# A change to a kernel

A Trainium2 kernel in Tile for eight cores. Each change is traced through the code before it is run; then its result is given, and at the end why.

## The reference

~~~python
import numpy as np
import jax
import jax.numpy as jnp
def _softmax(x, axis=-1):
    return jax.nn.softmax(x, axis=axis)
def _gelu(x):
    return jax.nn.gelu(x, approximate=True)
def _silu(x):
    return jax.nn.silu(x)
def _sigmoid(x):
    return jax.nn.sigmoid(x)
def _layernorm(x, axis=-1, eps=1e-05):
    m = jnp.mean(x, axis=axis, keepdims=True)
    v = jnp.var(x, axis=axis, keepdims=True)
    return (x - m) / jnp.sqrt(v + eps)
def _scatter_add(tgt, idx, src, axis=0):
    return tgt.at[idx].add(src)
def _segment_sum(src, seg, n):
    return jax.ops.segment_sum(src, seg, n)
kernel_name = 'mk_conv_seq_d2_conv_nchw256_r2_9fb0ec'
def setup_float32(seed: int=0):
    np.random.seed(seed)
    _w = jnp.asarray
    def _rec_inputs():
        import jax
        import jax.numpy as jnp
        _gk = jax.random.key(0)
        x = 7.22e-05 + 1 * jax.random.normal(jax.random.fold_in(_gk, 1), (8, 128, 32, 32), jnp.float32)
        return x
    x = _rec_inputs()
    def _L0_conv_setup():
        import jax, jax.numpy as jnp
        import numpy as np
        C = 128
        C_BAR = C // 8
        key = jax.random.key(0)
        ks = jax.random.split(key, 8)
        B, H, W = (8, 32, 32)
        s = lambda fan_in: 1.0 / np.sqrt(fan_in)
        x = jax.random.normal(ks[0], (B, C, H, W), dtype=jnp.float32)
        Wf = jax.random.normal(ks[1], (C_BAR, C), dtype=jnp.float32) * s(C)
        bf = jax.random.normal(ks[2], (C_BAR,), dtype=jnp.float32) * 0.01
        Wg = jax.random.normal(ks[3], (C_BAR, C), dtype=jnp.float32) * s(C)
        bg = jax.random.normal(ks[4], (C_BAR,), dtype=jnp.float32) * 0.01
        Wh = jax.random.normal(ks[5], (C, C), dtype=jnp.float32) * s(C)
        bh = jax.random.normal(ks[6], (C,), dtype=jnp.float32) * 0.01
        gamma = jnp.full((1,), 0.5, dtype=jnp.float32)
        return {'x': x, 'Wf': Wf, 'bf': bf, 'Wg': Wg, 'bg': bg, 'Wh': Wh, 'bh': bh, 'gamma': gamma}
    _L0_conv_all = _L0_conv_setup()
    _L0_conv_in = {k: v for k, v in _L0_conv_all.items() if k in ('Wf', 'bf', 'Wg', 'bg', 'Wh', 'bh', 'gamma')}
    del _L0_conv_all
    def _L1_conv_setup():
        import jax, jax.numpy as jnp
        import numpy as np
        NUM_GROUPS = 32
        NUM_FEATURES = 128
        EPS = 1e-05
        key = jax.random.key(0)
        x = jax.random.normal(key, (32, NUM_FEATURES, 32, 32), dtype=jnp.float32)
        gamma = jnp.ones((NUM_FEATURES,), jnp.float32)
        beta = jnp.zeros((NUM_FEATURES,), jnp.float32)
        return {'x': x, 'gamma': gamma, 'beta': beta}
    _L1_conv_all = _L1_conv_setup()
    _L1_conv_in = {k: v for k, v in _L1_conv_all.items() if k in ('gamma', 'beta')}
    del _L1_conv_all
    return {'x': x, 'L0_conv_Wf': _L0_conv_in['Wf'], 'L0_conv_bf': _L0_conv_in['bf'], 'L0_conv_Wg': _L0_conv_in['Wg'], 'L0_conv_bg': _L0_conv_in['bg'], 'L0_conv_Wh': _L0_conv_in['Wh'], 'L0_conv_bh': _L0_conv_in['bh'], 'L0_conv_gamma': _L0_conv_in['gamma'], 'L1_conv_gamma': _L1_conv_in['gamma'], 'L1_conv_beta': _L1_conv_in['beta']}
def reference_float32(x, L0_conv_Wf, L0_conv_bf, L0_conv_Wg, L0_conv_bg, L0_conv_Wh, L0_conv_bh, L0_conv_gamma, L1_conv_gamma, L1_conv_beta):
    import jax
    import jax.numpy as jnp
    def _L0_conv_ref(x, Wf, bf, Wg, bg, Wh, bh, gamma):
        import jax, jax.numpy as jnp
        import numpy as np
        C = 128
        C_BAR = C // 8
        B, Cc, H, W = x.shape
        N = H * W
        xf = x.reshape(B, Cc, N)
        x_f = jnp.einsum('oc,bcn->bon', Wf, xf) + bf[None, :, None]
        x_g = jnp.einsum('oc,bcn->bon', Wg, xf) + bg[None, :, None]
        x_h = jnp.einsum('oc,bcn->bon', Wh, xf) + bh[None, :, None]
        s = jnp.einsum('bci,bcj->bij', x_f, x_g)
        beta = jax.nn.softmax(s, axis=-1)
        o = jnp.einsum('bci,bij->bcj', x_h, beta).reshape(B, Cc, H, W)
        return x + gamma[0] * o
    def _L1_conv_ref(x, gamma, beta):
        import jax, jax.numpy as jnp
        import numpy as np
        NUM_GROUPS = 32
        NUM_FEATURES = 128
        EPS = 1e-05
        B, C, H, W = x.shape
        k = NUM_FEATURES // NUM_GROUPS
        x_flat = x.reshape(B, C, H * W)
        nrm = jnp.linalg.norm(x_flat, axis=2, keepdims=True)
        x_n = x_flat / jnp.maximum(nrm, 1e-12)
        cos = jnp.einsum('bcn,bdn->cd', x_n, x_n) / B
        _, idx = jax.lax.top_k(-jnp.abs(cos).T, k)
        s = x.sum(axis=(2, 3))
        sq = (x * x).sum(axis=(2, 3))
        gs = s + s[:, idx[:, 1:]].sum(axis=-1)
        gsq = sq + sq[:, idx[:, 1:]].sum(axis=-1)
        N = k * H * W
        mean = gs / N
        var = gsq / N - mean * mean
        inv = jax.lax.rsqrt(var + EPS)
        x_hat = (x - mean[:, :, None, None]) * inv[:, :, None, None]
        return gamma[None, :, None, None] * x_hat + beta[None, :, None, None]
    def _gn(v, G=32, eps=1e-05):
        B_, C_, H_, W_ = v.shape
        g = v.reshape(B_, G, C_ // G, H_, W_)
        m = jnp.mean(g, axis=(2, 3, 4), keepdims=True)
        s = jnp.var(g, axis=(2, 3, 4), keepdims=True)
        return ((g - m) / jnp.sqrt(s + eps)).reshape(v.shape)
    def _ln_c(v, eps=1e-06):
        m = jnp.mean(v, axis=1, keepdims=True)
        s = jnp.var(v, axis=1, keepdims=True)
        return (v - m) / jnp.sqrt(s + eps)
    def _ln_t(v, eps=1e-05):
        m = jnp.mean(v, axis=-1, keepdims=True)
        s = jnp.var(v, axis=-1, keepdims=True)
        return (v - m) / jnp.sqrt(s + eps)
    def _to_tokens(v):
        B_, C_, H_, W_ = v.shape
        return v.reshape(B_, C_, H_ * W_).transpose(0, 2, 1)
    def _from_tokens(t, like):
        B_, C_, H_, W_ = like.shape
        return t.transpose(0, 2, 1).reshape(B_, C_, H_, W_)
    x = _L0_conv_ref(x, L0_conv_Wf, L0_conv_bf, L0_conv_Wg, L0_conv_bg, L0_conv_Wh, L0_conv_bh, L0_conv_gamma)
    x = _L1_conv_ref(x, L1_conv_gamma, L1_conv_beta)
    return x
_drawn_inputs = setup_float32
def setup_float32(seed=0):
    import zlib
    import numpy as np
    out = dict(_drawn_inputs(seed))
    spreads = {'L1_conv_gamma': (1.0, 0.2), 'L1_conv_beta': (0.0, 0.1)}
    factors = {'L0_conv_bf': 5.102, 'L0_conv_bg': 8.0, 'L0_conv_bh': 3.777}
    for name, (base, spread) in spreads.items():
        noise = np.random.default_rng([zlib.crc32(name.encode()), seed]).standard_normal(out[name].shape)
        drawn = base * np.exp(spread * noise) if base else spread * noise
        out[name] = jnp.asarray(drawn.astype(out[name].dtype))
    for name, factor in factors.items():
        out[name] = (out[name] * factor).astype(out[name].dtype)
    return out
def setup_inputs():
    return {k: jnp.asarray(v).astype(jnp.bfloat16) for k, v in setup_float32(0).items()}
def reference(**inputs):
    out = reference_float32(**{k: v.astype(jnp.float32) for k, v in inputs.items()})
    return jax.tree.map(lambda v: v.astype(jnp.bfloat16), out)
~~~

## The kernel

This version passes the check below.

~~~python
from concourse import mybir
from concourse.masks import make_identity
F32 = mybir.dt.float32
BF16 = mybir.dt.bfloat16
F16 = mybir.dt.float16
ALU = mybir.AluOpType
AF = mybir.ActivationFunctionType
AX = mybir.AxisListType
NB, C, N = 8, 128, 1024
CB = 16
NCH = 8
GROUPS = [list(range(8))]
def input_shard_spec():
    return {"x": (("core_a", "core_b", "hbm"), None, None, None)}
def kernel(tc, ins, outs):
    nc = tc.nc
    out = outs[0]
    x = ins["x"][0].rearrange("c h w -> c (h w)")
    outv = out.rearrange("b c h w -> c b (h w)")
    with (
        tc.sbuf_pool(name="const", bufs=1) as cp,
        tc.sbuf_pool(name="work", bufs=1) as wp,
        tc.sbuf_pool(name="p", bufs=3) as pp,
        tc.sbuf_pool(name="small", bufs=3) as sp,
    ):
        x_sb = wp.tile([C, N], BF16, name="x_sb")
        wf = cp.tile([CB, C], BF16, name="wf")
        wg = cp.tile([CB, C], BF16, name="wg")
        wh = cp.tile([C, C], BF16, name="wh")
        bf = cp.tile([CB, 1], BF16, name="bf")
        bh = cp.tile([1, C], BF16, name="bh")
        gam = cp.tile([C, 1], BF16, name="gam")
        g1 = cp.tile([C, 1], BF16, name="g1")
        b1 = cp.tile([C, 1], BF16, name="b1")
        nc.sync.dma_start(out=x_sb[:, 0:512], in_=x[:, 0:512])
        nc.scalar.dma_start(out=wf[:], in_=ins["L0_conv_Wf"][:, :])
        nc.scalar.dma_start(out=wg[:], in_=ins["L0_conv_Wg"][:, :])
        nc.sync.dma_start(out=x_sb[:, 512:1024], in_=x[:, 512:1024])
        nc.scalar.dma_start(out=wh[:], in_=ins["L0_conv_Wh"][:, :])
        nc.gpsimd.dma_start(out=bf[:], in_=ins["L0_conv_bf"][:].unsqueeze(1))
        nc.gpsimd.dma_start(out=bh[:], in_=ins["L0_conv_bh"][:].unsqueeze(0))
        nc.gpsimd.dma_start(out=gam[:], in_=ins["L0_conv_gamma"][:].unsqueeze(0).to_broadcast([C, 1]))
        nc.gpsimd.dma_start(out=g1[:], in_=ins["L1_conv_gamma"][:].unsqueeze(1))
        nc.gpsimd.dma_start(out=b1[:], in_=ins["L1_conv_beta"][:].unsqueeze(1))
        gamf = cp.tile([C, 1], F32, name="gamf")
        nc.vector.tensor_copy(out=gamf[:], in_=gam[:])
        ident = cp.tile([C, C], BF16, name="ident")
        make_identity(nc, ident[:])
        ident16 = cp.tile([C, C], F16, name="ident16")
        nc.vector.tensor_copy(out=ident16[:], in_=ident[:])
        identf = cp.tile([C, C], F32, name="identf")
        nc.vector.tensor_copy(out=identf[:], in_=ident[:])
        iota3 = cp.tile([C, 3, C], F32, name="iota3")
        nc.gpsimd.iota(iota3[:], pattern=[[0, 3], [1, C]], base=0, channel_multiplier=0, allow_small_or_imprecise_dtypes=True)
        ones = cp.tile([1, C], BF16, name="ones")
        nc.vector.memset(ones[:], 1.0)
        half = cp.tile([C, 1], F32, name="half")
        nc.gpsimd.memset(half[:], -0.5)
        eps = cp.tile([C, 1], F32, name="eps")
        nc.gpsimd.memset(eps[:], 1e-5)
        yT = wp.tile([C, NCH, C + 1], BF16, name="yT")
        nc.gpsimd.memset(yT[:, :, C : C + 1], 1.0)
        y_all = wp.tile([C, NB, N], BF16, name="y_all")
        cs_all = wp.tile([C, NB, 66], F32, name="cs_all")
        A = cp.tile([C, C], BF16, name="A")
        bv = cp.tile([C, 1], F32, name="bv")
        whT = cp.tile([C, C], BF16, name="whT")
        v = wp.tile([C, N], BF16, name="v")
        hT = wp.tile([C, NCH, C], F32, name="hT")
        y_bf = wp.tile([C, N], BF16, name="y_bf")
        with (
            tc.psum_pool(name="ps_y", bufs=1) as psy,
            tc.psum_pool(name="ps_s", bufs=3) as pss,
        ):
            pre = pss.tile([C, 1024], F32, name="s")
            nc.tensor.matmul(pre[:, 0:C], lhsT=wf[:], rhs=wg[:], start=True, stop=True)
            nc.tensor.matmul(pre[:, 512 : 512 + 1], lhsT=wg[:], rhs=bf[:], start=True, stop=True)
            nc.vector.tensor_copy(out=A[:], in_=pre[:, 0:C])
            nc.vector.tensor_copy(out=bv[:], in_=pre[:, 512:513])
            pre2 = pss.tile([C, 2048], BF16, name="s")
            nc.tensor.transpose(pre2[:, 0:C], wh[:], ident[:])
            nc.vector.tensor_copy(out=whT[:], in_=pre2[:, 0:C])
            vp = pss.tile([C, 1024], F32, name="s")
            for h in range(2):
                sl = slice(h * 512, h * 512 + 512)
                nc.tensor.matmul(vp[:, sl], lhsT=A[:], rhs=x_sb[:, sl], start=True, stop=True)
            nc.vector.tensor_scalar(out=v[:, 0:512], in0=vp[:, 0:512], scalar1=bv[:, 0:1], scalar2=None, op0=ALU.add)
            nc.scalar.activation(v[:, 512:1024], vp[:, 512:1024], AF.Identity, bias=bv[:, 0:1])
            y_ps = psy.tile([C, N], F32, name="y_ps")
            for h in range(2):
                sl = slice(h * 512, h * 512 + 512)
                nc.tensor.matmul(y_ps[:, sl], lhsT=ident[:], rhs=x_sb[:, sl], start=True, stop=False)
            def scores(i):
                s = pss.tile([C, 1024], F32, name="s")
                for h in range(2):
                    sl = slice(h * 512, h * 512 + 512)
                    nc.tensor.matmul(s[:, sl], lhsT=v[:, i * 128 : i * 128 + 128], rhs=x_sb[:, sl], start=True, stop=True)
                return s
            s_cur = scores(0)
            hp = pss.tile([C, 1024], F32, name="s")
            for i in range(NCH):
                o = hp[:, i * 128 : i * 128 + 128]
                nc.tensor.matmul(o, lhsT=ones[:], rhs=bh[:], start=True, stop=False, skip_group_check=True)
                nc.tensor.matmul(o, lhsT=x_sb[:, i * 128 : i * 128 + 128], rhs=whT[:], start=False, stop=True, skip_group_check=True)
            nc.scalar.activation(hT[:].rearrange("p a b -> p (a b)"), hp[:], AF.Copy, scale=gamf[:, 0:1])
            for i in range(NCH):
                s_next = scores(i + 1) if i + 1 < NCH else None
                nm = sp.tile([C, 1], F32, name="nm")
                nc.vector.tensor_reduce(out=nm[:], in_=s_cur[:], axis=AX.X, op=ALU.max, negate=True)
                P = pp.tile([C, N], BF16, name="P")
                rs = sp.tile([C, 1], F32, name="rs")
                nc.scalar.activation(P[:], s_cur[:], AF.Exp, bias=nm[:, 0:1], accum_out=rs[:])
                rr = sp.tile([C, 1], F32, name="rr")
                nc.vector.reciprocal(rr[:], rs[:])
                hn = sp.tile([C, C], BF16, name="hn")
                nc.vector.tensor_scalar(out=hn[:], in0=hT[:, i, :], scalar1=rr[:, 0:1], scalar2=None, op0=ALU.mult)
                for h in range(2):
                    sl = slice(h * 512, h * 512 + 512)
                    nc.tensor.matmul(y_ps[:, sl], lhsT=hn[:], rhs=P[:, sl], start=False, stop=(i == NCH - 1))
                s_cur = s_next
            nc.vector.tensor_copy(out=y_bf[:, 0:512], in_=y_ps[:, 0:512])
            nc.scalar.copy(y_bf[:, 512:1024], y_ps[:, 512:1024])
        with (
            tc.psum_pool(name="ps_t", bufs=2) as pst,
            tc.psum_pool(name="ps_g", bufs=1) as psg,
        ):
            for q in range(2):
                tp = pst.tile([C, 4, C], BF16, name="tp")
                for k in range(4):
                    j = q * 4 + k
                    nc.tensor.transpose(tp[:, k, :], y_bf[:, j * 128 : j * 128 + 128], ident[:])
                if q == 0:
                    nc.vector.tensor_copy(out=yT[:, 0:4, 0:C], in_=tp[:])
                else:
                    nc.scalar.copy(yT[:, 4:8, 0:C], tp[:])
            G = psg.tile([C, C + 1], F32, name="G")
            for j in range(NCH):
                nc.tensor.matmul(G[:], lhsT=yT[:, j, 0:C], rhs=yT[:, j, :], start=(j == 0), stop=(j == NCH - 1))
            cs = wp.tile([C, 66], F32, name="cs")
            Gs = wp.tile([C, C], F32, name="Gs")
            junk = wp.tile([C, C], F32, name="junk")
            sq = wp.tile([C, 1], F32, name="sq")
            nc.scalar.copy(cs[:, 64:65], G[:, C : C + 1])
            nc.vector.scalar_tensor_tensor(out=junk[:], in0=G[:, 0:C], scalar=1.0, in1=identf[:], op0=ALU.mult, op1=ALU.mult, accum_out=cs[:, 65:66])
            nc.scalar.copy(Gs[:], G[:, 0:C])
            nc.gpsimd.tensor_scalar(out=sq[:], in0=cs[:, 65:66], scalar1=1e-24, scalar2=None, op0=ALU.max)
            r = wp.tile([C, 1], F32, name="r")
            nc.gpsimd.tensor_tensor(out=r[:], in0=sq[:], in1=half[:], op=ALU.pow)
            D = wp.tile([C, C], F32, name="D")
            nc.vector.tensor_scalar(out=D[:], in0=identf[:], scalar1=r[:, 0:1], scalar2=None, op0=ALU.mult)
            GD = psg.tile([C, C], F32, name="GD")
            nc.tensor.matmul(GD[:], lhsT=Gs[:], rhs=D[:], start=True, stop=True)
            nc.vector.tensor_scalar(out=cs[:, 0:64].bitcast(F16), in0=GD[:], scalar1=r[:, 0:1], scalar2=None, op0=ALU.mult)
            with tc.collective(replica_groups=GROUPS, shared_outs=[cs_all[:], y_all[:]], sems=2) as cc:
                i1 = cc.remote_dma_broadcast_einops(cs_all[:], cs[:], remote_sem=cc.sems[0], repeat="R p f -> S p R f")
                i2 = cc.remote_dma_broadcast_einops(y_all[:], y_bf[:], remote_sem=cc.sems[1], repeat="R p f -> S p R f")
                cc.wait_inc(cc.sems[0], i1, acquire=[cs_all[:]])
                cc.wait_inc(cc.sems[1], i2, acquire=[y_all[:]])
            CC = psg.tile([C, C], F32, name="CC")
            for b in range(NB):
                nc.tensor.matmul(CC[:], lhsT=ident16[:], rhs=cs_all[:, b, 0:64].bitcast(F16), start=(b == 0), stop=(b == NB - 1))
            na = wp.tile([C, C], F32, name="na")
            nc.vector.tensor_scalar(out=na[:].bitcast(mybir.dt.int32), in0=CC[:].bitcast(mybir.dt.int32), scalar1=-2147483648, scalar2=None, op0=ALU.bitwise_or)
            m8 = wp.tile([C, 8], F32, name="m8")
            nc.vector.max(out=m8[:], in_=na[:])
            ix = wp.tile([C, 8], mybir.dt.uint32, name="ix")
            nc.vector.max_index(out=ix[:], in_max=m8[:], in_values=na[:])
            ixf = wp.tile([C, 8], F32, name="ixf")
            nc.vector.tensor_copy(out=ixf[:], in_=ix[:])
            oh = wp.tile([C, 3, C], BF16, name="oh")
            nc.vector.tensor_tensor(out=oh[:], in0=iota3[:], in1=ixf[:, 1:4].unsqueeze(2).to_broadcast([C, 3, C]), op=ALU.is_equal)
            MT = psg.tile([C, C], F32, name="MT")
            nc.tensor.matmul(MT[:], lhsT=ident[:], rhs=ident[:], start=True, stop=False)
            for k in range(3):
                nc.tensor.matmul(MT[:], lhsT=oh[:, k, :], rhs=ident[:], start=False, stop=(k == 2))
            MTs = wp.tile([C, C], F32, name="MTs")
            nc.vector.tensor_scalar(out=MTs[:], in0=MT[:], scalar1=1.0 / 4096.0, scalar2=None, op0=ALU.mult)
            gs = psg.tile([C, 2, NB], F32, name="gs")
            nc.tensor.matmul(gs[:], lhsT=MTs[:], rhs=cs_all[:, :, 64:66].rearrange("p b t -> p t b"), start=True, stop=True)
            mean = wp.tile([C, NB], F32, name="mean")
            msq = wp.tile([C, NB], F32, name="msq")
            var = wp.tile([C, NB], F32, name="var")
            a = wp.tile([C, NB], F32, name="a")
            d = wp.tile([C, NB], F32, name="d")
            nc.scalar.activation(msq[:], gs[:, 0, :], AF.Square)
            nc.vector.tensor_copy(out=mean[:], in_=gs[:, 0, :])
            nc.vector.tensor_tensor(out=var[:], in0=gs[:, 1, :], in1=msq[:], op=ALU.subtract)
            nc.scalar.activation(var[:], var[:], AF.Sqrt, bias=eps[:, 0:1])
            nc.vector.reciprocal(a[:], var[:])
            nc.vector.tensor_scalar(out=a[:], in0=a[:], scalar1=g1[:, 0:1], scalar2=None, op0=ALU.mult)
            nc.vector.scalar_tensor_tensor(out=d[:], in0=mean[:], scalar=-1.0, in1=a[:], op0=ALU.mult, op1=ALU.mult)
            nc.vector.tensor_scalar(out=d[:], in0=d[:], scalar1=b1[:, 0:1], scalar2=None, op0=ALU.add)
            o_sb = wp.tile([C, NB, N], BF16, name="o_sb")
            for b in range(NB):
                nc.vector.tensor_scalar(out=o_sb[:, b, :], in0=y_all[:, b, :], scalar1=a[:, b : b + 1], scalar2=d[:, b : b + 1], op0=ALU.mult, op1=ALU.add)
                eng = nc.sync if b % 2 == 0 else nc.scalar
                eng.dma_start(out=outv[:, b, :], in_=o_sb[:, b, :])
~~~

## The check

Each version is built for the chip and then run in the instruction-level simulator with its race detector on. The run must end, and the outputs must be finite and agree with the reference within bounds. A version can fail by a data race, a semaphore race, a deadlock, NaN or inf, wrong values, a read of memory that it has not written, or a refusal by the build. The simulator fills memory that was never written with NaN and refuses most reads of bytes that still belong to an earlier tile. Tile gives a tile its slot at its first write; tiles of one tag take their slots in the order in which the code first writes them, while other ready work may be reordered; a deadlock over slots is found when the kernel is built.

## Change 1, to the kernel above

~~~diff
--- before.py
+++ after.py
@@ -1,8 +1,12 @@
 from concourse import mybir
 from concourse.masks import make_identity
+from concourse.libnrt import ArmIdentity
+from concourse.kernels.custom_comms.operand import get_peer_info
 F32 = mybir.dt.float32
 BF16 = mybir.dt.bfloat16
 F16 = mybir.dt.float16
+I32 = mybir.dt.int32
+U32 = mybir.dt.uint32
 ALU = mybir.AluOpType
 AF = mybir.ActivationFunctionType
 AX = mybir.AxisListType
@@ -10,18 +14,37 @@
 CB = 16
 NCH = 8
 GROUPS = [list(range(8))]
+CHIP_NODE = 128
+Z_LO, Z_HI = 1e-25, 1e25
 def input_shard_spec():
     return {"x": (("core_a", "core_b", "hbm"), None, None, None)}
+def _routes():
+    pa = {}
+    for k in range(CHIP_NODE):
+        arm = ArmIdentity(k, n=CHIP_NODE)
+        pa[arm.logical] = arm.pa
+    routes = {}
+    for src, p in pa.items():
+        routes[src] = get_peer_info(p, pa[src - src % 8])
+    counts = {
+        sum(bin(routes[base + r].peer_dma_mask).count("1") for r in range(1, 8))
+        for base in range(0, CHIP_NODE, 8)
+    }
+    assert len(counts) == 1
+    return routes, counts.pop()
 def kernel(tc, ins, outs):
     nc = tc.nc
     out = outs[0]
     x = ins["x"][0].rearrange("c h w -> c (h w)")
     outv = out.rearrange("b c h w -> c b (h w)")
+    routes, arrivals = _routes()
     with (
         tc.sbuf_pool(name="const", bufs=1) as cp,
         tc.sbuf_pool(name="work", bufs=1) as wp,
         tc.sbuf_pool(name="p", bufs=3) as pp,
         tc.sbuf_pool(name="small", bufs=3) as sp,
+        tc.psum_pool(name="ps_s", bufs=2) as pss,
+        tc.psum_pool(name="ps_1", bufs=1) as ps1,
     ):
         x_sb = wp.tile([C, N], BF16, name="x_sb")
         wf = cp.tile([CB, C], BF16, name="wf")
@@ -32,166 +55,192 @@
         gam = cp.tile([C, 1], BF16, name="gam")
         g1 = cp.tile([C, 1], BF16, name="g1")
         b1 = cp.tile([C, 1], BF16, name="b1")
+        nc.sync.dma_start(out=wf[:], in_=ins["L0_conv_Wf"][:, :])
+        nc.scalar.dma_start(out=wg[:], in_=ins["L0_conv_Wg"][:, :])
+        nc.gpsimd.dma_start(out=bf[:], in_=ins["L0_conv_bf"][:].unsqueeze(1))
         nc.sync.dma_start(out=x_sb[:, 0:512], in_=x[:, 0:512])
-        nc.scalar.dma_start(out=wf[:], in_=ins["L0_conv_Wf"][:, :])
-        nc.scalar.dma_start(out=wg[:], in_=ins["L0_conv_Wg"][:, :])
-        nc.sync.dma_start(out=x_sb[:, 512:1024], in_=x[:, 512:1024])
-        nc.scalar.dma_start(out=wh[:], in_=ins["L0_conv_Wh"][:, :])
-        nc.gpsimd.dma_start(out=bf[:], in_=ins["L0_conv_bf"][:].unsqueeze(1))
-        nc.gpsimd.dma_start(out=bh[:], in_=ins["L0_conv_bh"][:].unsqueeze(0))
-        nc.gpsimd.dma_start(out=gam[:], in_=ins["L0_conv_gamma"][:].unsqueeze(0).to_broadcast([C, 1]))
-        nc.gpsimd.dma_start(out=g1[:], in_=ins["L1_conv_gamma"][:].unsqueeze(1))
-        nc.gpsimd.dma_start(out=b1[:], in_=ins["L1_conv_beta"][:].unsqueeze(1))
-        gamf = cp.tile([C, 1], F32, name="gamf")
-        nc.vector.tensor_copy(out=gamf[:], in_=gam[:])
+        nc.scalar.dma_start(out=x_sb[:, 512:1024], in_=x[:, 512:1024])
+        nc.sync.dma_start(out=wh[:], in_=ins["L0_conv_Wh"][:, :])
+        nc.sync.dma_start(out=bh[:], in_=ins["L0_conv_bh"][:].unsqueeze(0))
+        nc.scalar.dma_start(out=gam[:], in_=ins["L0_conv_gamma"][:].unsqueeze(0).to_broadcast([C, 1]))
         ident = cp.tile([C, C], BF16, name="ident")
         make_identity(nc, ident[:])
-        ident16 = cp.tile([C, C], F16, name="ident16")
-        nc.vector.tensor_copy(out=ident16[:], in_=ident[:])
-        identf = cp.tile([C, C], F32, name="identf")
-        nc.vector.tensor_copy(out=identf[:], in_=ident[:])
-        iota3 = cp.tile([C, 3, C], F32, name="iota3")
-        nc.gpsimd.iota(iota3[:], pattern=[[0, 3], [1, C]], base=0, channel_multiplier=0, allow_small_or_imprecise_dtypes=True)
         ones = cp.tile([1, C], BF16, name="ones")
         nc.vector.memset(ones[:], 1.0)
-        half = cp.tile([C, 1], F32, name="half")
-        nc.gpsimd.memset(half[:], -0.5)
+        onesf = cp.tile([C, C], F32, name="onesf")
+        nc.vector.memset(onesf[:], 1.0)
         eps = cp.tile([C, 1], F32, name="eps")
-        nc.gpsimd.memset(eps[:], 1e-5)
-        yT = wp.tile([C, NCH, C + 1], BF16, name="yT")
-        nc.gpsimd.memset(yT[:, :, C : C + 1], 1.0)
+        nc.vector.memset(eps[:], 1e-5)
+        warm = cp.tile([C, 512], BF16, name="warm")
+        nc.vector.memset(warm[:], 0.0)
+        nc.scalar.preload_act_table_set("natural_log_exp_and_others")
+        pid = nc.partition_id()
         y_all = wp.tile([C, NB, N], BF16, name="y_all")
         cs_all = wp.tile([C, NB, 66], F32, name="cs_all")
         A = cp.tile([C, C], BF16, name="A")
         bv = cp.tile([C, 1], F32, name="bv")
         whT = cp.tile([C, C], BF16, name="whT")
+        gamf = cp.tile([C, 1], F32, name="gamf")
         v = wp.tile([C, N], BF16, name="v")
-        hT = wp.tile([C, NCH, C], F32, name="hT")
+        yT = wp.tile([C, NCH, C + 1], BF16, name="yT")
         y_bf = wp.tile([C, N], BF16, name="y_bf")
-        with (
-            tc.psum_pool(name="ps_y", bufs=1) as psy,
-            tc.psum_pool(name="ps_s", bufs=3) as pss,
-        ):
-            pre = pss.tile([C, 1024], F32, name="s")
-            nc.tensor.matmul(pre[:, 0:C], lhsT=wf[:], rhs=wg[:], start=True, stop=True)
-            nc.tensor.matmul(pre[:, 512 : 512 + 1], lhsT=wg[:], rhs=bf[:], start=True, stop=True)
-            nc.vector.tensor_copy(out=A[:], in_=pre[:, 0:C])
-            nc.vector.tensor_copy(out=bv[:], in_=pre[:, 512:513])
-            pre2 = pss.tile([C, 2048], BF16, name="s")
-            nc.tensor.transpose(pre2[:, 0:C], wh[:], ident[:])
-            nc.vector.tensor_copy(out=whT[:], in_=pre2[:, 0:C])
-            vp = pss.tile([C, 1024], F32, name="s")
+        cs = wp.tile([C, 66], F32, name="cs")
+        zs = wp.tile([C, NCH], F32, name="zs")
+        ident16 = cp.tile([C, C], F16, name="ident16")
+        identf = cp.tile([C, C], F32, name="identf")
+        iota3 = cp.tile([C, 3, C], F32, name="iota3")
+        warm_ps = ps1.tile([C, 512], F32, name="hp0")
+        for _ in range(7):
+            nc.tensor.matmul(warm_ps[:], lhsT=warm[:, 0:C], rhs=warm[:], start=True, stop=True)
+        pre = pss.tile([C, 1024], F32, name="s")
+        nc.tensor.matmul(pre[:, 0:C], lhsT=wf[:], rhs=wg[:], start=True, stop=True)
+        nc.vector.tensor_copy(out=A[:], in_=pre[:, 0:C])
+        nc.tensor.matmul(pre[:, 512:513], lhsT=wg[:], rhs=bf[:], start=True, stop=True)
+        nc.vector.tensor_copy(out=bv[:], in_=pre[:, 512:513])
+        vp = pss.tile([C, 1024], F32, name="s")
+        for h in range(2):
+            sl = slice(h * 512, h * 512 + 512)
+            nc.tensor.matmul(vp[:, sl], lhsT=A[:], rhs=x_sb[:, sl], start=True, stop=True)
+        nc.vector.tensor_scalar(out=v[:, 0:128], in0=vp[:, 0:128], scalar1=bv[:, 0:1], scalar2=None, op0=ALU.add)
+        nc.vector.tensor_scalar(out=v[:, 128:512], in0=vp[:, 128:512], scalar1=bv[:, 0:1], scalar2=None, op0=ALU.add)
+        nc.scalar.activation(v[:, 512:1024], vp[:, 512:1024], AF.Identity, bias=bv[:, 0:1])
+        def scores(i):
+            s = pss.tile([C, 1024], F32, name="s")
             for h in range(2):
                 sl = slice(h * 512, h * 512 + 512)
-                nc.tensor.matmul(vp[:, sl], lhsT=A[:], rhs=x_sb[:, sl], start=True, stop=True)
-            nc.vector.tensor_scalar(out=v[:, 0:512], in0=vp[:, 0:512], scalar1=bv[:, 0:1], scalar2=None, op0=ALU.add)
-            nc.scalar.activation(v[:, 512:1024], vp[:, 512:1024], AF.Identity, bias=bv[:, 0:1])
-            y_ps = psy.tile([C, N], F32, name="y_ps")
-            for h in range(2):
-                sl = slice(h * 512, h * 512 + 512)
-                nc.tensor.matmul(y_ps[:, sl], lhsT=ident[:], rhs=x_sb[:, sl], start=True, stop=False)
-            def scores(i):
-                s = pss.tile([C, 1024], F32, name="s")
-                for h in range(2):
-                    sl = slice(h * 512, h * 512 + 512)
-                    nc.tensor.matmul(s[:, sl], lhsT=v[:, i * 128 : i * 128 + 128], rhs=x_sb[:, sl], start=True, stop=True)
-                return s
+                nc.tensor.matmul(s[:, sl], lhsT=v[:, i * 128 : i * 128 + 128], rhs=x_sb[:, sl], start=True, stop=True)
+            return s
+        hps = []
+        def values():
+            wt = ps1.tile([C, 1024], BF16, name="yTa")
+            nc.tensor.transpose(wt[:, 0:C], wh[:], ident[:])
+            nc.vector.tensor_copy(out=whT[:], in_=wt[:, 0:C])
+            nc.vector.tensor_copy(out=gamf[:], in_=gam[:])
+            for q in range(2):
+                hp = ps1.tile([C, 4, C], F32, name=f"hp{q}")
+                hps.append(hp)
+                for k in range(4):
+                    i = q * 4 + k
+                    nc.tensor.matmul(hp[:, k, :], lhsT=ones[:], rhs=bh[:], start=(k == 0), stop=False, skip_group_check=True)
+                    nc.tensor.matmul(hp[:, k, :], lhsT=x_sb[:, i * 128 : i * 128 + 128], rhs=whT[:], start=False, stop=True, skip_group_check=True)
+        def attend(safe):
+            ys = None
             s_cur = scores(0)
-            hp = pss.tile([C, 1024], F32, name="s")
-            for i in range(NCH):
-                o = hp[:, i * 128 : i * 128 + 128]
-                nc.tensor.matmul(o, lhsT=ones[:], rhs=bh[:], start=True, stop=False, skip_group_check=True)
-                nc.tensor.matmul(o, lhsT=x_sb[:, i * 128 : i * 128 + 128], rhs=whT[:], start=False, stop=True, skip_group_check=True)
-            nc.scalar.activation(hT[:].rearrange("p a b -> p (a b)"), hp[:], AF.Copy, scale=gamf[:, 0:1])
+            if not hps:
+                values()
             for i in range(NCH):
                 s_next = scores(i + 1) if i + 1 < NCH else None
-                nm = sp.tile([C, 1], F32, name="nm")
-                nc.vector.tensor_reduce(out=nm[:], in_=s_cur[:], axis=AX.X, op=ALU.max, negate=True)
                 P = pp.tile([C, N], BF16, name="P")
-                rs = sp.tile([C, 1], F32, name="rs")
-                nc.scalar.activation(P[:], s_cur[:], AF.Exp, bias=nm[:, 0:1], accum_out=rs[:])
+                if safe:
+                    nm = sp.tile([C, 1], F32, name="nm")
+                    nc.vector.tensor_reduce(out=nm[:], in_=s_cur[:], axis=AX.X, op=ALU.max, negate=True)
+                    nc.scalar.activation(P[:], s_cur[:], AF.Exp, bias=nm[:, 0:1], accum_out=zs[:, i : i + 1])
+                else:
+                    nc.scalar.activation(P[:], s_cur[:], AF.Exp, accum_out=zs[:, i : i + 1])
+                if ys is None:
+                    ys = [ps1.tile([C, 4, C], F32, name=n) for n in ("yTa", "yTb")]
+                    for j in range(NCH):
+                        nc.tensor.matmul(ys[j // 4][:, j % 4, :], lhsT=x_sb[:, j * 128 : j * 128 + 128], rhs=ident[:], start=(j % 4 == 0), stop=False, skip_group_check=True)
                 rr = sp.tile([C, 1], F32, name="rr")
-                nc.vector.reciprocal(rr[:], rs[:])
+                nc.vector.reciprocal(rr[:], zs[:, i : i + 1])
                 hn = sp.tile([C, C], BF16, name="hn")
-                nc.vector.tensor_scalar(out=hn[:], in0=hT[:, i, :], scalar1=rr[:, 0:1], scalar2=None, op0=ALU.mult)
-                for h in range(2):
-                    sl = slice(h * 512, h * 512 + 512)
-                    nc.tensor.matmul(y_ps[:, sl], lhsT=hn[:], rhs=P[:, sl], start=False, stop=(i == NCH - 1))
+                nc.vector.tensor_scalar(out=hn[:], in0=hps[i // 4][:, i % 4, :], scalar1=rr[:, 0:1], scalar2=gamf[:, 0:1], op0=ALU.mult, op1=ALU.mult)
+                for j in range(NCH):
+                    nc.tensor.matmul(ys[j // 4][:, j % 4, :], lhsT=P[:, j * 128 : j * 128 + 128], rhs=hn[:], start=False, stop=(i == NCH - 1), skip_group_check=True)
                 s_cur = s_next
-            nc.vector.tensor_copy(out=y_bf[:, 0:512], in_=y_ps[:, 0:512])
-            nc.scalar.copy(y_bf[:, 512:1024], y_ps[:, 512:1024])
-        with (
-            tc.psum_pool(name="ps_t", bufs=2) as pst,
-            tc.psum_pool(name="ps_g", bufs=1) as psg,
-        ):
-            for q in range(2):
-                tp = pst.tile([C, 4, C], BF16, name="tp")
-                for k in range(4):
-                    j = q * 4 + k
-                    nc.tensor.transpose(tp[:, k, :], y_bf[:, j * 128 : j * 128 + 128], ident[:])
-                if q == 0:
-                    nc.vector.tensor_copy(out=yT[:, 0:4, 0:C], in_=tp[:])
+            nc.vector.tensor_copy(out=yT[:, 0:4, 0:C], in_=ys[0][:])
+            nc.scalar.copy(yT[:, 4:8, 0:C], ys[1][:])
+            G = pss.tile([C, 1024], F32, name="s")
+            for j in range(NCH):
+                nc.tensor.matmul(G[:, 0 : C + 1], lhsT=yT[:, j, 0:C], rhs=yT[:, j, :], start=(j == 0), stop=(j == NCH - 1))
+            tp = ps1.tile([C, 1024], BF16, name="yTa")
+            tq = ps1.tile([C, 1024], BF16, name="yTb")
+            for j in range(NCH):
+                t = tp if j < 4 else tq
+                nc.tensor.transpose(t[:, (j % 4) * 128 : (j % 4) * 128 + 128], yT[:, j, 0:C], ident[:])
+            dg = wp.tile([C, C], F32, name="dg")
+            nc.vector.scalar_tensor_tensor(out=dg[:], in0=G[:, 0:C], scalar=1e-24, in1=identf[:], op0=ALU.max, op1=ALU.mult, accum_out=cs[:, 65:66])
+            sqb = pss.tile([C, 1024], F32, name="s")
+            nc.tensor.matmul(sqb[:, 0:C], lhsT=onesf[:], rhs=dg[:], start=True, stop=True)
+            rc = wp.tile([C, 1], F32, name="rc")
+            nc.scalar.activation(rc[:], cs[:, 65:66], AF.Ln)
+            nc.scalar.activation(rc[:], rc[:], AF.Exp, scale=-0.5)
+            rb = wp.tile([C, C], F32, name="rb")
+            nc.scalar.activation(rb[:], sqb[:, 0:C], AF.Ln)
+            nc.scalar.activation(rb[:], rb[:], AF.Exp, scale=-0.5)
+            nc.vector.scalar_tensor_tensor(out=cs[:, 0:64].bitcast(F16), in0=G[:, 0:C], scalar=rc[:, 0:1], in1=rb[:], op0=ALU.mult, op1=ALU.mult)
+            nc.vector.tensor_copy(out=cs[:, 64:65], in_=G[:, C : C + 1])
+            nc.vector.tensor_copy(out=y_bf[:, 0:512], in_=tp[:, 0:512])
+            nc.scalar.copy(y_bf[:, 512:1024], tq[:, 0:512])
+        nc.vector.tensor_copy(out=ident16[:], in_=ident[:])
+        nc.vector.tensor_copy(out=identf[:], in_=ident[:])
+        nc.gpsimd.iota(iota3[:], pattern=[[0, 3], [1, C]], base=0, channel_multiplier=0, allow_small_or_imprecise_dtypes=True)
+        nc.vector.memset(yT[:, :, C : C + 1], 1.0)
+        nc.gpsimd.dma_start(out=g1[:], in_=ins["L1_conv_gamma"][:].unsqueeze(1))
+        nc.gpsimd.dma_start(out=b1[:], in_=ins["L1_conv_beta"][:].unsqueeze(1))
+        attend(False)
+        lo = wp.tile([C, NCH], F32, name="lo")
+        cnt = wp.tile([C, 1], F32, name="cnt")
+        flag = wp.tile([1, 1], I32, name="flag")
+        nc.vector.tensor_scalar(out=lo[:], in0=zs[:], scalar1=Z_LO, scalar2=None, op0=ALU.is_ge)
+        nc.vector.scalar_tensor_tensor(out=lo[:], in0=zs[:], scalar=Z_HI, in1=lo[:], op0=ALU.is_le, op1=ALU.mult, accum_out=cnt[:])
+        fl = pss.tile([C, 1024], F32, name="s")
+        nc.tensor.matmul(fl[0:1, 0:1], lhsT=onesf[:, 0:1], rhs=cnt[:], start=True, stop=True)
+        nc.vector.tensor_copy(out=flag[:], in_=fl[0:1, 0:1])
+        good = nc.values_load(flag[0:1, 0:1], min_val=0, max_val=C * NCH)
+        with tc.If(good < C * NCH):
+            attend(True)
+        with tc.collective(replica_groups=GROUPS, shared_outs=[cs_all[:], y_all[:]], sems=2) as cc:
+            for arm in tc.SwitchCoreId([mybir.EngineType.Pool], n=CHIP_NODE):
+                r = arm.logical % 8
+                to = routes[arm.logical]
+                how = dict(pid=to.peer_pid, routing_id=to.peer_routing_id, dma_engine_mask=to.peer_dma_mask)
+                if r == 0:
+                    cc.wait_entry_barrier(synchronizes=[])
                 else:
-                    nc.scalar.copy(yT[:, 4:8, 0:C], tp[:])
-            G = psg.tile([C, C + 1], F32, name="G")
-            for j in range(NCH):
-                nc.tensor.matmul(G[:], lhsT=yT[:, j, 0:C], rhs=yT[:, j, :], start=(j == 0), stop=(j == NCH - 1))
-            cs = wp.tile([C, 66], F32, name="cs")
-            Gs = wp.tile([C, C], F32, name="Gs")
-            junk = wp.tile([C, C], F32, name="junk")
-            sq = wp.tile([C, 1], F32, name="sq")
-            nc.scalar.copy(cs[:, 64:65], G[:, C : C + 1])
-            nc.vector.scalar_tensor_tensor(out=junk[:], in0=G[:, 0:C], scalar=1.0, in1=identf[:], op0=ALU.mult, op1=ALU.mult, accum_out=cs[:, 65:66])
-            nc.scalar.copy(Gs[:], G[:, 0:C])
-            nc.gpsimd.tensor_scalar(out=sq[:], in0=cs[:, 65:66], scalar1=1e-24, scalar2=None, op0=ALU.max)
-            r = wp.tile([C, 1], F32, name="r")
-            nc.gpsimd.tensor_tensor(out=r[:], in0=sq[:], in1=half[:], op=ALU.pow)
-            D = wp.tile([C, C], F32, name="D")
-            nc.vector.tensor_scalar(out=D[:], in0=identf[:], scalar1=r[:, 0:1], scalar2=None, op0=ALU.mult)
-            GD = psg.tile([C, C], F32, name="GD")
-            nc.tensor.matmul(GD[:], lhsT=Gs[:], rhs=D[:], start=True, stop=True)
-            nc.vector.tensor_scalar(out=cs[:, 0:64].bitcast(F16), in0=GD[:], scalar1=r[:, 0:1], scalar2=None, op0=ALU.mult)
-            with tc.collective(replica_groups=GROUPS, shared_outs=[cs_all[:], y_all[:]], sems=2) as cc:
-                i1 = cc.remote_dma_broadcast_einops(cs_all[:], cs[:], remote_sem=cc.sems[0], repeat="R p f -> S p R f")
-                i2 = cc.remote_dma_broadcast_einops(y_all[:], y_bf[:], remote_sem=cc.sems[1], repeat="R p f -> S p R f")
-                cc.wait_inc(cc.sems[0], i1, acquire=[cs_all[:]])
-                cc.wait_inc(cc.sems[1], i2, acquire=[y_all[:]])
-            CC = psg.tile([C, C], F32, name="CC")
-            for b in range(NB):
-                nc.tensor.matmul(CC[:], lhsT=ident16[:], rhs=cs_all[:, b, 0:64].bitcast(F16), start=(b == 0), stop=(b == NB - 1))
-            na = wp.tile([C, C], F32, name="na")
-            nc.vector.tensor_scalar(out=na[:].bitcast(mybir.dt.int32), in0=CC[:].bitcast(mybir.dt.int32), scalar1=-2147483648, scalar2=None, op0=ALU.bitwise_or)
-            m8 = wp.tile([C, 8], F32, name="m8")
-            nc.vector.max(out=m8[:], in_=na[:])
-            ix = wp.tile([C, 8], mybir.dt.uint32, name="ix")
-            nc.vector.max_index(out=ix[:], in_max=m8[:], in_values=na[:])
-            ixf = wp.tile([C, 8], F32, name="ixf")
-            nc.vector.tensor_copy(out=ixf[:], in_=ix[:])
-            oh = wp.tile([C, 3, C], BF16, name="oh")
-            nc.vector.tensor_tensor(out=oh[:], in0=iota3[:], in1=ixf[:, 1:4].unsqueeze(2).to_broadcast([C, 3, C]), op=ALU.is_equal)
-            MT = psg.tile([C, C], F32, name="MT")
-            nc.tensor.matmul(MT[:], lhsT=ident[:], rhs=ident[:], start=True, stop=False)
-            for k in range(3):
-                nc.tensor.matmul(MT[:], lhsT=oh[:, k, :], rhs=ident[:], start=False, stop=(k == 2))
-            MTs = wp.tile([C, C], F32, name="MTs")
-            nc.vector.tensor_scalar(out=MTs[:], in0=MT[:], scalar1=1.0 / 4096.0, scalar2=None, op0=ALU.mult)
-            gs = psg.tile([C, 2, NB], F32, name="gs")
-            nc.tensor.matmul(gs[:], lhsT=MTs[:], rhs=cs_all[:, :, 64:66].rearrange("p b t -> p t b"), start=True, stop=True)
-            mean = wp.tile([C, NB], F32, name="mean")
-            msq = wp.tile([C, NB], F32, name="msq")
-            var = wp.tile([C, NB], F32, name="var")
-            a = wp.tile([C, NB], F32, name="a")
-            d = wp.tile([C, NB], F32, name="d")
-            nc.scalar.activation(msq[:], gs[:, 0, :], AF.Square)
-            nc.vector.tensor_copy(out=mean[:], in_=gs[:, 0, :])
-            nc.vector.tensor_tensor(out=var[:], in0=gs[:, 1, :], in1=msq[:], op=ALU.subtract)
-            nc.scalar.activation(var[:], var[:], AF.Sqrt, bias=eps[:, 0:1])
-            nc.vector.reciprocal(a[:], var[:])
-            nc.vector.tensor_scalar(out=a[:], in0=a[:], scalar1=g1[:, 0:1], scalar2=None, op0=ALU.mult)
-            nc.vector.scalar_tensor_tensor(out=d[:], in0=mean[:], scalar=-1.0, in1=a[:], op0=ALU.mult, op1=ALU.mult)
-            nc.vector.tensor_scalar(out=d[:], in0=d[:], scalar1=b1[:, 0:1], scalar2=None, op0=ALU.add)
-            o_sb = wp.tile([C, NB, N], BF16, name="o_sb")
-            for b in range(NB):
-                nc.vector.tensor_scalar(out=o_sb[:, b, :], in0=y_all[:, b, :], scalar1=a[:, b : b + 1], scalar2=d[:, b : b + 1], op0=ALU.mult, op1=ALU.add)
-                eng = nc.sync if b % 2 == 0 else nc.scalar
-                eng.dma_start(out=outv[:, b, :], in_=o_sb[:, b, :])
+                    cc.remote_dma(cs_all[:, r, :], cs[:], remote_sem=cc.sems[0], **how)
+                    cc.remote_dma(y_all[:, r, :], y_bf[:], remote_sem=cc.sems[1], **how)
+            with tc.If(pid == 0):
+                cc.wait_inc(cc.sems[0], arrivals, acquire=[cs_all[:]])
+                cc.wait_inc(cc.sems[1], arrivals, acquire=[y_all[:]])
+                nc.vector.tensor_copy(out=cs_all[:, 0, :], in_=cs[:])
+                CC = pss.tile([C, 1024], F32, name="s")
+                for b in range(NB):
+                    src = cs if b == 0 else cs_all[:, b, :]
+                    nc.tensor.matmul(CC[:, 0:C], lhsT=ident16[:], rhs=src[:, 0:64].bitcast(F16), start=(b == 0), stop=(b == NB - 1))
+                na = wp.tile([C, C], F32, name="na")
+                nc.vector.tensor_scalar(out=na[:].bitcast(I32), in0=CC[:, 0:C].bitcast(I32), scalar1=-2147483648, scalar2=None, op0=ALU.bitwise_or)
+                m8 = wp.tile([C, 8], F32, name="m8")
+                nc.vector.max(out=m8[:], in_=na[:])
+                ix = wp.tile([C, 8], U32, name="ix")
+                nc.vector.max_index(out=ix[:], in_max=m8[:], in_values=na[:])
+                oh = wp.tile([C, 3, C], BF16, name="oh")
+                nc.vector.tensor_tensor(out=oh[:], in0=iota3[:], in1=ix[:, 1:4].unsqueeze(2).to_broadcast([C, 3, C]), op=ALU.is_equal)
+                MT = pss.tile([C, 1024], F32, name="s")
+                nc.tensor.matmul(MT[:, 0:C], lhsT=ident[:], rhs=ident[:], start=True, stop=False)
+                for k in range(3):
+                    nc.tensor.matmul(MT[:, 0:C], lhsT=oh[:, k, :], rhs=ident[:], start=False, stop=(k == 2))
+                MTs = wp.tile([C, C], F32, name="MTs")
+                nc.vector.tensor_scalar(out=MTs[:], in0=MT[:, 0:C], scalar1=1.0 / 4096.0, scalar2=None, op0=ALU.mult)
+                gs = pss.tile([C, 1024], F32, name="s")
+                nc.tensor.matmul(gs[:, 0:16], lhsT=MTs[:], rhs=cs_all[:, :, 64:66].rearrange("p b t -> p t b"), start=True, stop=True)
+                msq = wp.tile([C, NB], F32, name="msq")
+                var = wp.tile([C, NB], F32, name="var")
+                nm1 = wp.tile([C, NB], F32, name="nm1")
+                rstd = wp.tile([C, NB], F32, name="rstd")
+                a = wp.tile([C, NB], F32, name="a")
+                d = wp.tile([C, NB], F32, name="d")
+                nc.scalar.activation(msq[:], gs[:, 0:8], AF.Square)
+                nc.vector.tensor_tensor(out=var[:], in0=gs[:, 8:16], in1=msq[:], op=ALU.subtract)
+                nc.vector.tensor_scalar(out=nm1[:], in0=gs[:, 0:8], scalar1=g1[:, 0:1], scalar2=-1.0, op0=ALU.mult, op1=ALU.mult)
+                nc.scalar.activation(var[:], var[:], AF.Ln, bias=eps[:, 0:1])
+                nc.scalar.activation(rstd[:], var[:], AF.Exp, scale=-0.5)
+                nc.vector.tensor_tensor(out=d[:], in0=nm1[:], in1=rstd[:], op=ALU.mult)
+                nc.vector.tensor_scalar(out=d[:], in0=d[:], scalar1=b1[:, 0:1], scalar2=None, op0=ALU.add)
+                nc.vector.tensor_scalar(out=a[:], in0=rstd[:], scalar1=g1[:, 0:1], scalar2=None, op0=ALU.mult)
+                o_sb = wp.tile([C, NB, N], BF16, name="o_sb")
+                for b in range(NB):
+                    src = y_bf[:] if b == 0 else y_all[:, b, :]
+                    nc.vector.tensor_scalar(out=o_sb[:, b, :], in0=src, scalar1=a[:, b : b + 1], scalar2=d[:, b : b + 1], op0=ALU.mult, op1=ALU.add)
+                    eng = nc.sync if b % 2 == 0 else nc.scalar
+                    eng.dma_start(out=outv[:, b, :], in_=o_sb[:, b, :])
~~~

### Trace

1. Hunks in order.
   - Imports and `_routes()`: a route per logical core to the first core of its group of 8, plus `arrivals`, a sum of mask bit counts.
   - PSUM pools are now kernel-wide: `ps_s` (bufs=2, tag `s`) and `ps_1` (bufs=1, tags `hp0`, `hp1`, `yTa`, `yTb`).
   - Loads move between queues. `onesf`, `warm`, a table preload, `pid` and `zs` are added.
   - `hT`, `half`, `junk`, `Gs`, `D` and `r` go away.
   - `attend(safe)` accumulates y transposed in `ys`, then builds G, the transposes back, and the normalised G.
   - `attend(False)` is followed by a flag and `tc.If(good < C * NCH)` around `attend(True)`.
   - Broadcasts become seven sends to core 0. Statistics and stores run under `tc.If(pid == 0)`.

2. Does PSUM fit? Tag `s` is [C,1024] F32, 4 KiB, two banks, times 2 slots: 4 banks. `hp0` and `hp1` are 512 F32 each, one bank. `yTa` and `yTb` hold at most 2 KiB (4x128 F32 or 1024 BF16), one bank each. The total is 8 banks, exactly the 8 that the Trainium skill's PSUM page gives.

3. Can the slots deadlock?
   - Tag `s` in first-write order: `pre`, `vp`, scores 0, scores 1 and so on.
   - Scores 0 takes the slot of `pre`, freed after `A` and `bv` are copied. Scores 1 takes that of `vp`, freed after `v` is written.
   - At i=3, scores 4 takes the slot of scores 2, whose only reader is the Exp of i=2. At i=7 nothing new is requested.
   - `G` takes the slot of scores 6 and `sqb` that of scores 7. `fl` takes that of `sqb` after its Ln.
   - `yTa` goes `wt`, then `ys[0]`, then `tp`. `wt` is freed by the `whT` copy, and `ys[0]` by the copy to `yT`, which the transposes need anyway.
   - `hp0` goes `warm_ps`, then `hps[0]`; `warm_ps` has no reader. No cycle appears.

4. Do the shared-bank groups keep their sums? In `hps[0]`, only k=0 has `start=(k == 0)`, clearing the bank's bits. The ones-row product for k=1 has start=False on clear bits, so it overwrites, and the x product then adds. `ys` does the same with j=0 and j=4. The PSUM page names this idiom: first flag only on the first matmul issued in the bank, with disjoint columns. For k=0 and k=1, inputs become ready together, so nothing favours k=1 first. No second start hits an open group.

5. Is the transposed attention right? `ys` for j starts as x_block.T @ ident, giving [n, c]. Each i adds P[:, j block].T @ hn, the sum over i of P[i,n]·h[i,c]·rr·gamma. That matches x + gamma·o. `hn` reads PSUM once and takes `rr` and `gamf`, both F32, satisfying the equal-dtype rule for two pointer scalars. `gamf` is written in `values()` before the first `hn`.

6. Can Exp without the maximum overflow? f and g have 16 components of about unit variance, so s has a spread near 4, more for a long f row, with extremes around 20 to 35. exp(35) is 1.6e15, within F32 and BF16, and below `Z_HI`. A row sum of 1024 terms lies well above 1e-25. The common row factor cancels through `rr`.

7. Are moved names written before reading? `identf`, `ident16`, `iota3` and the ones column of `yT` are written above the `attend(False)` call; the body runs only when called. `onesf`, `eps` and `warm` have memsets. `cs` columns 0:64, 64 and 65 are all written. Nothing is read from `y_all[:, 0, :]`, which no one writes: the last loop takes `y_bf` for b=0. `cs_all[:, 0, :]` is filled by a vector copy before `gs` reads all eight rows.

8. Is the normalised G right? `dg` is diag(G) with zeros elsewhere, accumulated into column 65. onesf.T @ dg puts diag[n] in every row. Ln then Exp at -0.5 gives the inverse norms; the product is the cosine. `gs` columns 0:8 are sums and 8:16 squares, because the rhs runs t then b. `nm1`·`rstd`+beta and `rstd`·gamma match the reference. Multi-input vector operations have at most one PSUM tensor.

9. Can operand forms be refused? `gs[:, 0:16]` is a flat output against a [C,2,8] rhs; 16 elements agree on both sides. `oh` compares F32 with uint32 `ix`; VectorE works in FP32 and converts integers, exact below 2^24. `src = cs` is a tile sliced as `src[:, 0:64]`, legal indexing. Whether the builder wants equal ranks in the matmul is not printed; the element counts close it as far as the lines go.

10. Is the fallback branch taken, and is it consistent? Each row of `lo` sums to 8, ones.T @ cnt gives 1024, so `good < 1024` is false. If built, `attend(True)` finds `hps` non-empty and reuses live banks, and takes `yTa` and `yTb` after `tp` and `tq` are copied out.

11. Do the sends and waits match? Cores 1 to 7 each send `cs` and `y_bf` to disjoint rows r, on separate semaphores. Core 0 waits for `arrivals`, which equals the bits of seven masks, each of the seven senders once; the assert makes it one number for every group. A full count therefore needs every engine of every sender, so no partial set meets it. Both waits acquire the buffers before the vector copy and the matmuls. `cs_all` and `y_all` have their own tags, so an early arrival overwrites no other tile. How the entry barrier is counted inside `remote_dma` is left out.

12. Only core 0 stores `outv`. Formerly every core stored the full output. Which core's copy is compared is not in the printed lines. Input sharding splits the batch over cores while the output holds all 8 images, so core 0's copy is complete.

13. Weighing: no certain fault was found. Residual risks are the output of cores 1 to 7, the entry barrier with `synchronizes=[]`, and the flat `gs` output. The riskiest new access is core 0's read of `cs_all` and `y_all`, closed by `cc.wait_inc(cc.sems[0], arrivals, acquire=[cs_all[:]])` and its pair on `sems[1]`. The forecast is a pass.

Verdict before the run: it passes the check (chance of passing: 71 in 100).

### Result

The version passed the check.

## Why change 1 passed

A near version gave wrong values:

~~~text
AssertionError: relative error 9.260589e-01 > 2e-2
assert 0.926058945385895 < 0.02
~~~

From that version to this one:

~~~diff
--- before.py
+++ after.py
@@ -74,7 +74,5 @@
         warm = cp.tile([C, 512], BF16, name="warm")
         nc.vector.memset(warm[:], 0.0)
-        dum = cp.tile([C, 1], F32, name="dum")
-        nc.scalar.activation(dum[:], eps[:], AF.Ln, bias=eps[:, 0:1])
-        nc.scalar.activation(dum[:], eps[:], AF.Exp)
+        nc.scalar.preload_act_table_set("natural_log_exp_and_others")
         pid = nc.partition_id()
         y_all = wp.tile([C, NB, N], BF16, name="y_all")
@@ -124,5 +122,5 @@
                 for k in range(4):
                     i = q * 4 + k
-                    nc.tensor.matmul(hp[:, k, :], lhsT=ones[:], rhs=bh[:], start=True, stop=False, skip_group_check=True)
+                    nc.tensor.matmul(hp[:, k, :], lhsT=ones[:], rhs=bh[:], start=(k == 0), stop=False, skip_group_check=True)
                     nc.tensor.matmul(hp[:, k, :], lhsT=x_sb[:, i * 128 : i * 128 + 128], rhs=whT[:], start=False, stop=True, skip_group_check=True)
         def attend(safe):
@@ -143,5 +141,5 @@
                     ys = [ps1.tile([C, 4, C], F32, name=n) for n in ("yTa", "yTb")]
                     for j in range(NCH):
-                        nc.tensor.matmul(ys[j // 4][:, j % 4, :], lhsT=x_sb[:, j * 128 : j * 128 + 128], rhs=ident[:], start=True, stop=False, skip_group_check=True)
+                        nc.tensor.matmul(ys[j // 4][:, j % 4, :], lhsT=x_sb[:, j * 128 : j * 128 + 128], rhs=ident[:], start=(j % 4 == 0), stop=False, skip_group_check=True)
                 rr = sp.tile([C, 1], F32, name="rr")
                 nc.vector.reciprocal(rr[:], zs[:, i : i + 1])
~~~

The place most easily broken is the residual seed of `ys`. Four seed matmuls, j=0..3, write disjoint columns of the one bank `yTa` before any attention product is added; j=4..7 do the same in `yTb`.

The deciding rule is on the Trainium skill's PSUM page: a matmul with the first flag clears the has_written bits of the whole 2 KiB bank in the quadrants it writes. A later matmul without the flag overwrites where the bit is clear.

The near version had `start=True` on every seed. The starts of j=1, 2 and 3 cleared the bits of the blocks before them, so at i=0 the products with start=False replaced x in j=0, 1, 2 instead of adding. Likewise j=4, 5, 6 were replaced. Only j=3 and j=7 kept x, so six of eight blocks held gamma·o alone. Finite values with `relative error 9.260589e-01 > 2e-2` fit that; the message names no tile. The other two hunks do not account for an error of that size. Nothing reads `dum`, and in `hp` each start is followed in code order by its own x product.

`start=(j % 4 == 0)` leaves one clear per bank, before any seed of that bank sets its bits. The kernel before the change was protected by `y_ps` having one seed of 512 columns, a whole bank, per start. Its `hp` did restart inside a bank, but in code order each group there had finished before the next start.

The trace in hindsight. The forecast was right. Step 4 decided it: one first flag per bank, disjoint columns, for `ys`. It named the rule but did not trace what a start on every seed would erase.

Step 1, "seven sends to core 0", is false: seven cores each issue two `remote_dma` calls, 14 in all.

Step 4's "nothing favours k=1 first" was a guess about order. Step 9 left operand ranks open and step 11 the entry barrier; step 12 left open which core's copy is compared. The pass shows that none of these failed the check. It settles nothing for the chip. Step 6's score extremes were estimates; `tc.If(good < C * NCH)` runs `attend(True)` when a finite row sum lies outside `Z_LO` to `Z_HI`.

To carry over. When one wide PSUM accumulation is split into several column blocks of one bank whose groups stay open together, check that only the first matmul issued in that bank carries the start flag, since each further start makes the earlier blocks' next product overwrite their partial sums.
